# A change to a kernel

A Trainium2 kernel in raw Bass. Each change is traced through the code before it is run; then its result is given, and at the end why.

## The inputs

The reference program's inputs, by name, type and shape:

~~~text
x: float32 [3327, 128]
adj: float32 [3327, 3327]
L0_gnn_weight: float32 [256, 128]
L0_gnn_bias: float32 [128]
L0_ffn_hl_w: float32 [4, 32, 128]
L0_ffn_hl_b: float32 [4, 32]
L0_ffn_wq: float32 [4, 4, 32, 32]
L0_ffn_wk: float32 [4, 32, 32]
L0_ffn_wv: float32 [4, 32, 32]
L0_ffn_gate_w: float32 [4, 4, 128]
L0_ffn_gate_b: float32 [4, 4]
L0_ffn_ln_g: float32 [32]
L0_ffn_ln_b: float32 [32]
L0_ffn_fc1_w: float32 [32, 32]
L0_ffn_fc1_b: float32 [32]
L0_ffn_fc2_w: float32 [32, 32]
L0_ffn_fc2_b: float32 [32]
L0_ffn_fnorm_g: float32 [32]
L0_ffn_fnorm_b: float32 [32]
L0_ffn_fgate_w: float32 [4, 128]
L1_gnn_W1: float32 [128, 16]
L1_gnn_W2: float32 [16, 128, 128]
L1_gnn_b: float32 [16, 128]
L1_ffn_router_w: float32 [32, 128]
L1_ffn_router_b: float32 [32]
L1_ffn_W1: float32 [32, 128, 32]
L1_ffn_b1: float32 [32, 32]
L1_ffn_W2: float32 [32, 32, 128]
L1_ffn_b2: float32 [32, 128]
~~~

## The kernel

This version passes the check below. Parts that the changes do not touch are left out, as marked.

~~~python
from contextlib import ExitStack
import concourse.bass as bass
from concourse import mybir
ALU = mybir.AluOpType
ACT = mybir.ActivationFunctionType
X = mybir.AxisListType.X
F32 = mybir.dt.float32
F32R = mybir.dt.float32r
BF16 = mybir.dt.bfloat16
U32 = mybir.dt.uint32
P = 128
N = 3327
NT = -(-N // P)
NP = NT * P
D = 128
QT = 4
BLK = QT * P
NB = NT // QT
LT = NT - NB * QT
NH, NE, HD = 4, 4, 32
# ... lines 21 to 48 left out
    views, at = {}, 0
# ... lines 50 to 53 left out
def wait(eng, sem, value):
    if not isinstance(value, int) or value > 0:
        eng.wait_ge(sem, value)
class Links:
    def __init__(self, eng, sem, start=0, spare=None):
        self.eng, self.sem, self.start, self.n, self.spare = eng, sem, start, 0, spare
    def __call__(self, ins, apart=False):
        self.n += 1
        ins.then_inc(self.sem, 1)
        self.eng.wait_ge(self.sem, self.start + self.n)
# ... lines 64 to 67 left out
def layernorm_head(dve, link, src, cen, sq, stat, width, eps, std_asked):
# ... lines 69 to 74 left out
    dve.tensor_scalar(s1, s1, 1.0 / width, eps, ALU.mult, ALU.add).then_inc(std_asked, 1)
# ... lines 76 to 79 left out
def gnn0_program(nc, x_in, adj_main, adj_last, pack_in, xres, xn, sxT, kst, vals):
    with ExitStack() as ctx:
        sb = lambda name, shape, dt=F32: ctx.enter_context(nc.sbuf_tensor(f"g_{name}", shape, dt))
        ps = lambda name: ctx.enter_context(nc.psum_tensor(f"gp_{name}", [P, 512], F32))
        sem = lambda name: ctx.enter_context(nc.semaphore(f"g_{name}"))
# ... lines 85 to 89 left out
        st, spare = sb("st", [P, 2, 7]), sb("spare", [1, 1])
# ... lines 91 to 94 left out
        x_landed, pack_landed = sem("x_landed"), sem("pack_landed")
        adj_landed = [sem(f"adj_landed{i}") for i in range(len(PIECES))]
        (adj_used, links, var_ready, std_ready, xn_ready, xn_staged, near_copied, xn_turned, xnT_copied, h_ready,
         x_updated, row_ready, row_turned, hT_ready, sx_summed, sx_ready, k_summed, k_high_ready, k_ready,
         v_summed, v_ready) = (sem(x) for x in (
# ... lines 100 to 111 left out
        def _(sp):
            sp.dma_start(xres[:], x_in.rearrange("(t p) d -> p t d", p=P)).then_inc(x_landed, 16)
            sp.dma_start(wp[:], pack_in).then_inc(pack_landed, 16)
            def load(b, width, src):
                for i, (k0, k1) in enumerate(PIECES):
                    wait(sp, adj_used, len(PIECES) * (b - 1) + i + 1)
# ... lines 118 to 123 left out
        def _(dve):
            link = Links(dve, links)
            dve.wait_ge(x_landed, 16)
            for g, (t0, t1) in enumerate(FIRST):
# ... lines 128 to 130 left out
                dve.wait_ge(std_ready, g + 1)
# ... lines 132 to 134 left out
            def body(b, nt):
# ... lines 136 to 139 left out
                dve.scalar_tensor_tensor(xb, ps_h[:, 0:width].rearrange("p (t d) -> p t d", d=D), 0.0, xb,
                                         ALU.max, ALU.add).then_inc(x_updated, 1)
# ... lines 142 to 145 left out
                dve.wait_ge(std_ready, len(FIRST) + b + 1)
# ... lines 147 to 155 left out
        def _(act):
            for g, (t0, t1) in enumerate(FIRST):
                act.wait_ge(var_ready, g + 1)
                act.activation(st[:, 0, 0:t1 - t0], st[:, 1, 0:t1 - t0], ACT.Sqrt).then_inc(std_ready, 1)
            def sums(b, nt):
                width = nt * P
                act.wait_ge(adj_used, len(PIECES) * (b + 1))
                wait(act, h_ready, b)
                act.copy(near[:, 0:width], ps_near[:, 0:width]).then_inc(near_copied, 1)
                act.wait_ge(xn_turned, b + 1)
                act.copy(xnT[:, 0:width], ps_v[:, 0:width]).then_inc(xnT_copied, 1)
            def keys(b, nt):
                width = nt * P
                act.wait_ge(var_ready, len(FIRST) + b + 1)
                act.activation(st[:, 0, 0:nt], st[:, 1, 0:nt], ACT.Sqrt).then_inc(std_ready, 1)
# ... lines 171 to 175 left out
                act.copy(sxT[:, bass.ds(b * BLK, width)], sxb[:, 0:width]).then_inc(sx_ready, 1)
# ... lines 177 to 191 left out
        def _(pool):
            def stage(b, nt):
                pool.wait_ge(xn_ready, len(FIRST))
                wait(pool, xn_turned, b)
# ... lines 196 to 198 left out
        def _(pe):
            pe.wait_ge(pack_landed, 16)
            def piece(b, nt, i):
# ... lines 202 to 204 left out
                if i == 0:
                    wait(pe, near_copied, b)
# ... lines 207 to 210 left out
            def turn_xn(b, nt):
                pe.wait_ge(xn_staged, b + 1)
                wait(pe, v_ready, b)
# ... lines 214 to 216 left out
            def layer(b, nt):
                pe.wait_ge(near_copied, b + 1)
                pe.wait_ge(xnT_copied, b + 1)
                wait(pe, sx_ready, 2 * b)
# ... lines 221 to 235 left out
            def keys(b, nt):
                pe.wait_ge(sx_ready, 2 * b + 1)
                wait(pe, k_ready, NH * b)
# ... lines 239 to 245 left out
            def sums_beside(b, nt, b0, nt0):
# ... lines 247 to 251 left out
                keys(b0, nt0)
# ... lines 253 to 259 left out
            with pe.Fori(1, NB) as b:
                sums_beside(b, QT, b - 1, QT)
            sums_beside(NB, LT, NB - 1, QT)
            turn_row(NB, LT)
            project(NB, LT)
            keys(NB, LT)
def attention_program(nc, pack_in, sxT, kst, vals, rsum, o_scratch, prefetch):
    with ExitStack() as ctx:
        sb = lambda name, shape, dt=F32: ctx.enter_context(nc.sbuf_tensor(f"a_{name}", shape, dt))
        sem = lambda name: ctx.enter_context(nc.semaphore(f"a_{name}"))
# ... lines 270 to 272 left out
        kstat, vstat = sb("kstat", [P, BLK], F32R), sb("vstat", [P, QT, HD])
        qst = [sb(f"qst{i}", [P, NE, BLK], F32R) for i in range(2)]
        probs = [sb(f"probs{i}", [P, NE, BLK]) for i in range(QT)]
        pair_sum = [sb(f"pair_sum{i}", [P, NE, BLK]) for i in range(2)]
        m, m_chunk, m2 = sb("m", [P, 16]), sb("m_chunk", [P, 16]), sb("m2", [P, 16, 2])
        spare, zeros = sb("spare", [1, 1]), sb("zeros", [P, BLK], BF16)
        nothing = sb("nothing", [P, 1])
        o_tile, l_tile = [sb(f"o_tile{i}", [P, BLK]) for i in range(2)], sb("l_tile", [P, BLK])
        ps_slot = [ctx.enter_context(nc.psum_tensor(f"ap_slot{i}", [P, 512], F32)) for i in range(2)]
        ps_score = [ctx.enter_context(nc.psum_tensor(f"ap_score{i}", [P, 2, 512], F32)) for i in range(2)]
        ps_o = ctx.enter_context(nc.psum_tensor("ap_o", [P, 512], F32))
        ps_l = ctx.enter_context(nc.psum_tensor("ap_l", [P, 512], F32))
        pack_landed, masks_ready, m_cleared = sem("pack_landed"), sem("masks_ready"), sem("m_cleared")
        slot_ready, slot_free, q_high_ready, chunk_merged, max_half, max_split = (
# ... lines 287 to 293 stand in the diff
        block = ctx.enter_context(nc.Block())
        def keys_before(b, nt, n):
            return 8 * b * (b + 1) + n * (QT * b + nt)
        def chunks_before(b, n):
            return 2 * b * (b + 1) + n * (b + 1)
        def diagonal_groups(nt):
            groups = []
            for j in range(nt):
                together = BLK // P // (j + 1)
                groups += [(j, e, together) for e in range(0, NE, together)]
            return groups
        def first_slot(b):
            diagonal = len(diagonal_groups(QT))
            if first(b):
                return Slot(diagonal + 3, (diagonal + 3) % 2)
            last = diagonal - len(diagonal_groups(LT)) + (QT - LT) * NE * NB if isinstance(b, int) and b == NB else 0
            return Slot(2 + diagonal + 32 * b * b + (4 * diagonal - 4) * b - last, diagonal % 2)
        class Slot:
            def __init__(self, at, odd):
                self.at, self.odd = at, odd
            def take(self):
                at, odd = self.at, self.odd
                self.at, self.odd = at + 1, 1 - odd
                return at, ps_slot[odd]
            def jump(self, at):
                self.at = at
        def first(b):
            return isinstance(b, int) and b == 0
        def following(b, nt, next_nt, n, far=1):
# ... lines 323 to 325 left out
        def preceding(b, nt, n):
            if n > 0:
                return b, nt, n - 1
            return None if first(b) else (b - 1, QT, NH - 1)
        def for_blocks(eng, body):
            body(0, QT, QT)
            with eng.Fori(1, NB - 1) as b:
                body(b, QT, QT)
            body(NB - 1, QT, LT)
            body(NB, LT, 0)
        @block.sync
        def _(sp):
# ... lines 338 to 341 left out
                    sp.wait_ge(o_copied, NH * b + n + 1)
                    sp.dma_start(o_scratch[bass.ds(b, 1), :, n, 0:nt * P].rearrange("o p s -> (o p) s"),
                                 o_tile[n % 2][:, 0:nt * P]).then_inc(o_stored[n % 2], 16)
            for_blocks(sp, body)
            for stored in o_stored:
# ... lines 347 to 370 stand in the diff
            pool.wait_ge(masks_ready, 1)
            for_blocks(pool, body)
        @block.scalar
        def _(act):
            def stage_keys(n, first_tile, tiles, keys):
                wait(act, scores_ready, 2 * keys)
                act.copy(kstat[:, 0:tiles * P], kst[:, n, bass.ds(first_tile * P, tiles * P)]).then_inc(keys_staged, 1)
            def stage_values(n, first_tile, tiles, keys):
                wait(act, o_summed, keys)
                act.copy(vstat[:, 0:tiles, :], vals[:, bass.ds(first_tile, tiles), n * HD:(n + 1) * HD])\
                    .then_inc(vals_staged, 1)
            def queries(unit, slot):
                b, nt, n = unit
                s, to = slot.take()
                act.wait_ge(slot_ready, s + 1)
                for e in range(NE):
                    act.activation(qst[n % 2][0:HD, e, 0:nt * P], to[e * HD:(e + 1) * HD, 0:nt * P], ACT.Copy,
                                   scale=SCORE_SCALE).then_inc(q_high_ready, 1)
                act.wait_ge(q_high_ready, NE * (NH * b + n + 1))
# ... lines 390 to 396 stand in the diff
                for i in range(tiles):
                    wait(act, pair_added[i // 2], chunk_at)
                    for p in range(2):
                        act.wait_ge(scores_ready, 2 * (keys + i) + p + 1)
# ... lines 401 to 407 stand in the diff
                width = nt * P
                for n in range(NH):
                    keys, chunks = keys_before(b, nt, n), chunks_before(b, n)
                    ahead, before = following(b, nt, next_nt, n), preceding(b, nt, n)
                    far = following(b, nt, next_nt, n, 2)
                    if ahead:
                        for _ in diagonal_groups(ahead[1]):
                            slot.take()
                        slot.jump(slot.at + NE * ahead[1] * ahead[0])
                    if before:
                        slot.take()
                    chunk(n, b * QT, nt, keys, chunks, True, width, before)
                    if not first(b):
                        with act.Fori(0, b) as c:
                            at = keys + nt + QT * c
                            stage_keys(n, c * QT, QT, at)
                            chunk(n, c * QT, QT, at, chunks + 1 + c, False, width, None)
# ... lines 425 to 427 left out
                    wait(act, o_stored[n % 2], 16 * (NH // 2 * b + n // 2))
# ... lines 429 to 439 left out
            copy_sums((NB, LT, NH - 1))
        @block.vector
        def _(dve):
            dve.memset(m[:], 0.0).then_inc(m_cleared, 1)
            dve.memset(nothing[:], 0.0).then_inc(masks_ready, 1)
            dve.memset(zeros[:], 0.0).then_inc(masks_ready, 1)
            dve.memset(m_chunk[:], 0.0).then_inc(chunk_merged, 1)
# ... lines 447 to 450 left out
            def queries(unit, at, frees):
                b, nt, n = unit
                for e in range(NE):
                    if e == 0:
                        dve.wait_ge(q_high_ready, NE * (NH * b + n + 1))
                    last = dve.scalar_tensor_tensor(qst[n % 2][2 * HD:3 * HD, e, 0:nt * P], at[e * HD:(e + 1) * HD, 0:nt * P],
                                                    SCORE_SCALE, qst[n % 2][0:HD, e, 0:nt * P].bitcast(F32),
                                                    ALU.mult, ALU.subtract)
                last.then_inc(slot_free, frees)
            def maxima(slot, to, groups, width=None):
                for j, e, together in groups:
                    s, at = slot.take()
                    keys = width or (j + 1) * P
                    dve.wait_ge(slot_ready, s + 1)
                    dve.tensor_reduce(to[:].rearrange("p (e j) -> p e j", j=QT)[:, e:e + together, j],
                                      at[:, 0:together * keys].rearrange("p (e s) -> p e s", s=keys), X, ALU.max)\
                        .then_inc(slot_free, 1)
            def diagonal_maxima(unit, slot):
# ... lines 469 to 478 stand in the diff
                b, nt, n = unit
                dve.wait_ge(slot_free, slot.at)
                wait(dve, chunk_merged, 2 * b * (b - 1) + (n + 1) * b + 1)
                dve.tensor_scalar(m2[:, :, 0].bitcast(F32R), m[:], -1.0, None, ALU.mult).then_inc(max_half, 1)
                dve.wait_ge(max_half, NH * b + n + 1)
# ... lines 484 to 488 left out
                shape = [HD, 2, nt, P]
                for pair in (slice(0, 2), slice(2, 4)):
                    rows = qst[n % 2][3 * HD:, pair, 0:nt * P].rearrange("r e (j s) -> r e j s", s=P)
                    mine = w["sel"][3 * HD:].rearrange("r (e j) -> r e j", j=QT)[:, pair, 0:nt].unsqueeze(3).to_broadcast(shape)
                    dve.tensor_tensor(rows, at[3 * HD:, 0:P].unsqueeze(1).unsqueeze(1).to_broadcast(shape), mine,
# ... lines 494 to 499 left out
            def invert_sums(unit, slot):
                b, nt, n = unit
                s, at = slot.take()
                dve.wait_ge(slot_ready, s + 1)
                if not isinstance(b, int):
                    dve.memset(spare[:], 0.0)
# ... lines 506 to 517 stand in the diff
                            chunk_maxima(ahead, slot, 0)
# ... lines 519 to 531 stand in the diff
            slot = Slot(0, 0)
            queries((0, QT, 0), slot.take()[1], 1)
            diagonal_maxima((0, QT, 0), slot)
# ... lines 535 to 540 stand in the diff
            pe.wait_ge(pack_landed, 16)
            pe.wait_ge(masks_ready, 5)
            def queries(unit, slot):
                b, nt, n = unit
                s, to = slot.take()
                wait(pe, slot_free, s - 1)
                pe.matmul(to[:, 0:nt * P], w["wq"][:, n * P:(n + 1) * P], sxT[:, bass.ds(b * BLK, nt * P)],
                          start=True, stop=True).then_inc(slot_ready, 1)
            def for_max(unit, slot, j, first_e, together, c):
                b, nt, n = unit
                s, to = slot.take()
                wait(pe, slot_free, s - 1)
                diagonal = c is None
                width = (j + 1) * P if diagonal else BLK
                for i in range(together):
                    at = i * width
                    last = pe.matmul(to[:, at:at + width], qst[n % 2][0:3 * HD, first_e + i, j * P:(j + 1) * P],
                                     kst[0:3 * HD, n, bass.ds((b if diagonal else c) * BLK, width)], start=True, stop=True)
                    if diagonal:
# ... lines 560 to 562 left out
            def scores(n, keys, i, p, cols, diagonal):
                wait(pe, probs_ready, 2 * (keys + i - 1) + p + 1)
                for e in range(2):
                    last = pe.matmul(ps_score[p][:, e, cols], kstat[:, i * P:(i + 1) * P],
                                     qst[n % 2][:, 2 * p + e, cols], start=True, stop=True)
                    if diagonal:
                        last = pe.matmul(ps_score[p][:, e, cols.start:cols.start + P], ident16[:], mask_cols[:],
                                         start=False, stop=True, skip_group_check=True)
                last.then_inc(scores_ready, 1)
            def outputs(keys, i, cols, start):
                pe.wait_ge(probs_ready, 2 * (keys + i) + 2)
                for e in range(NE):
# ... lines 575 to 589 stand in the diff
                b, nt, n = unit
                s, to = slot.take()
                wait(pe, slot_free, s - 1)
                pe.wait_ge(l_copied, NH * b + n + 1)
                for j in range(nt):
                    last = pe.matmul(to[:, j * NE:(j + 1) * NE], l_tile[:, j * P:(j + 1) * P], w["first_rows"],
                                     start=True, stop=True)
                last.then_inc(slot_ready, 1)
            def chunk(unit, slot, ahead, maxima, before, keys, chunk_at, tiles, diagonal, queries_at=None):
                b, nt, n = unit
                width = nt * P
                cols = [slice(i * P if diagonal else 0, width) for i in range(tiles)]
                asks = diagonal and ahead is not None
                per = -(-len(maxima) // (tiles - asks))
                left, places = list(maxima), 0
                def some_maxima(share=1, last=False):
                    nonlocal places
                    places += share
                    if diagonal:
                        done = at * per + (per if last else per // 4 * (places - tile_places))
                    else:
                        done = places * len(maxima) // 16
                    count = max(0, done - (len(maxima) - len(left)))
                    for one in left[:count]:
                        for_max(ahead, slot, *one)
                    del left[:count]
                pe.wait_ge(keys_staged, chunk_at + 1)
                for i in range(tiles):
                    at, tile_places = i - asks, places
                    if diagonal and i == 0:
                        pe.wait_ge(shifted, 2 * (NH * b + n) + 1)
                    scores(n, keys, i, 0, cols[i], diagonal)
                    if i == 1 and asks:
                        pe.wait_ge(slot_free, queries_at)
                        pe.wait_ge(q_repeated, NH * ahead[0] + ahead[2] + 1)
                    if at >= 0:
                        some_maxima()
                    if diagonal and i == 0:
                        pe.wait_ge(shifted, 2 * (NH * b + n) + 2)
# ... lines 629 to 639 stand in the diff
                        if diagonal:
                            wait(pe, o_copied, NH * b + n)
# ... lines 642 to 648 stand in the diff
                assert not left
                if diagonal:
                    if before:
                        turn_sums(before, slot)
                    zero_sums()
            def turn_max(unit, slot):
                b, nt, n = unit
                s, to = slot.take()
                pe.wait_ge(max_split, NH * b + n + 1)
                wait(pe, slot_free, s - 1)
                pe.matmul(to[3 * HD:, 0:P], m2[:].rearrange("p g h -> p (g h)"), w["ident"], start=True, stop=True)\
                    .then_inc(slot_ready, 1)
            def body(b, nt, next_nt):
                slot = first_slot(b)
                for n in range(NH):
                    unit = (b, nt, n)
                    keys, chunks = keys_before(b, nt, n), chunks_before(b, n)
                    ahead, before = following(b, nt, next_nt, n), preceding(b, nt, n)
                    each, diagonal, queries_at = [], [], slot.at
                    if ahead:
                        each = [(j, e, 1) for j in range(ahead[1]) for e in range(NE)]
                        diagonal = [(*group, None) for group in diagonal_groups(ahead[1])]
                        if ahead[2] == 0:
                            diagonal += [(*one, b) for one in each]
                    chunk(unit, slot, ahead, diagonal, before, keys, chunks, nt, True, queries_at)
                    if not first(b):
                        start = slot.at
                        with pe.Fori(0, b) as c:
                            slot.jump(start + len(each) * c)
                            chunk(unit, slot, ahead, [(*one, c) for one in each], None,
                                  keys + nt + QT * c, chunks + 1 + c, QT, False)
                        slot.jump(start + len(each) * b)
# ... lines 681 to 686 left out
            slot, unit = Slot(0, 0), (0, QT, 0)
            queries(unit, slot)
            pe.wait_ge(slot_free, slot.at)
            pe.wait_ge(q_repeated, 1)
            for group in diagonal_groups(QT):
                for_max(unit, slot, *group, None)
            queries((0, QT, 1), slot)
            turn_max(unit, slot)
# ... lines 695 to 702 stand in the diff
        sb = lambda name, shape, dt=F32: ctx.enter_context(nc.sbuf_tensor(f"p_{name}", shape, dt))
        ps = lambda name: ctx.enter_context(nc.psum_tensor(f"pp_{name}", [P, 512], F32))
        sem = lambda name: ctx.enter_context(nc.semaphore(f"p_{name}"))
        w = pack_views(wp, PACK_POST)
        o_in, onT = sb("o_in", [P, NH, BLK]), sb("onT", [P, NH, BLK])
        sxb, turnT, hT, nodeT = sb("sxb", [P, BLK]), sb("turnT", [P, BLK]), sb("hT", [P, BLK]), sb("nodeT", [NODE_K, BLK])
        h, cen, sq = (sb(n, [P, QT, D]) for n in ("h", "cen", "sq"))
        fh, fcen, fsq, relu, nz, row = (sb(n, [P, QT, D]) for n in ("fh", "fcen", "fsq", "relu", "nz", "row"))
        st, fst = sb("st", [P, 2, QT * NH]), sb("fst", [P, 2, QT * NH])
# ... lines 712 to 717 left out
        links, flinks, z_links = sem("links"), sem("flinks"), sem("z_links")
        (o_landed, sx_staged, sx_spread, masked, gates_ready, gates_read, outs_ready, out0_mixed, sx_turned,
         exp_asked, exp_ready, fexp_asked, fexp_ready, var_ready, std_ready, fvar_ready, fstd_ready, mixed,
         row_ready, turned, turn_copied, fc_ready, fgate_ready, node_ready, nodeT_ready,
         node_copied, nb_ready, nb_copied, z_ready, z_scaled, z_summed) = (sem(x) for x in (
            "o_landed", "sx_staged", "sx_spread", "masked", "gates_ready", "gates_read", "outs_ready", "out0_mixed",
            "sx_turned", "exp_asked", "exp_ready", "fexp_asked", "fexp_ready", "var_ready", "std_ready",
# ... lines 725 to 730 left out
        def heads_view(tile, nt):
            return tile[:, 0:nt, :].rearrange("p t (n d) -> p (t n) d", d=HD)
        def run(eng, step):
# ... lines 734 to 737 left out
            with eng.Fori(3, NB - 1) as b:
                step((b, QT), (b - 1, QT), (b - 2, QT), (b + 1, QT))
            step((NB - 1, QT), (NB - 2, QT), (NB - 3, QT), (NB, LT))
            step((NB, LT), (NB - 1, QT), (NB - 2, QT), None)
            step(None, (NB, LT), (NB - 1, QT), None)
            step(None, None, (NB, LT), None)
        @block.sync
        def _(sp):
            def step(mix, ffn, zsum, ahead):
                if ahead:
                    b, nt = ahead
                    wait(sp, masked, NH * b)
# ... lines 750 to 754 left out
        def _(pool):
            def sum_z(b, nt):
                for j in range(nt):
# ... lines 758 to 761 left out
                    while width > D:
                        link(pool.tensor_tensor(terms[:, 0:width], terms[:, 0:width], terms[:, width:2 * width], ALU.add))
                        width //= 2
                    pool.tensor_tensor(z[:, bass.ds(b * QT + j, 1), :].rearrange("p o f -> p (o f)"),
                                       terms[:, 0:D], terms[:, D:2 * D], ALU.add).then_inc(z_summed, 1)
            with pool.Fori(0, NB) as b:
                sum_z(b, QT)
            sum_z(NB, LT)
        @block.scalar
        def _(act):
            def scale_z(zsum, first, last):
                if not zsum:
                    return
                b, nt = zsum
                for s in range(first, min(last, 4 * nt)):
                    j, q = s // 4, s % 4
                    act.wait_ge(z_ready, 16 * b + s + 1)
                    if q == 0:
                        wait(act, z_summed, QT * b + j - 1)
# ... lines 781 to 785 left out
            def root(stat, count, asked, ready, value):
                act.wait_ge(asked, value)
                act.activation(stat[:, 0, 0:count], stat[:, 1, 0:count], ACT.Sqrt).then_inc(ready, 1)
# ... lines 789 to 795 left out
            def step(mix, ffn, zsum, ahead):
                if zsum:
                    zb, znt = zsum
                    turn(zsum, 4, hT)
# ... lines 800 to 803 left out
                if zsum:
# ... lines 805 to 807 left out
                if mix:
                    b, nt = mix
                    exponent(gate[:, 0:nt * NH, :], exp_asked, exp_ready, b)
                scale_z(zsum, 0, 2)
                if ffn:
                    fb, fnt = ffn
                    turn(ffn, 2, turnT)
                    scale_z(zsum, 2, 4)
                if ahead:
# ... lines 817 to 827 stand in the diff
                    scale_z(zsum, 9, 10)
                    exponent(fgate[:, 0:fnt, :], fexp_asked, fexp_ready, fb)
                    scale_z(zsum, 10, 14)
                    root(fst, fnt, fvar_ready, fstd_ready, 2 * fb + 2)
                    scale_z(zsum, 14, 16)
                if zsum and not ffn:
                    scale_z(zsum, 2, 16)
# ... lines 835 to 837 left out
        def _(dve):
            dve.wait_ge(pack_landed, 16)
            def softmax_top(link, g, top, total, read, asked):
# ... lines 841 to 843 left out
                dve.tensor_tensor(g, g, top.unsqueeze(2).to_broadcast(shape), ALU.subtract).then_inc(asked, 1)
            def softmax_rest(link, g, total):
                link(dve.tensor_reduce(total, g, X, ALU.add))
                link(dve.reciprocal(total, total))
                link(dve.tensor_tensor(g, g, total.unsqueeze(2).to_broadcast(list(g.shape)), ALU.mult))
            def layernorm_rest(link, to, cen, stat, affine=None):
# ... lines 850 to 852 left out
                if affine:
                    link(last)
                    link(dve.tensor_tensor(to, to, w[affine[0]].unsqueeze(1).to_broadcast(shape), ALU.mult))
                    last = dve.tensor_tensor(to, to, w[affine[1]].unsqueeze(1).to_broadcast(shape), ALU.add)
                return last
            class Mix:
                def __init__(self, b, nt):
# ... lines 860 to 863 left out
                    self.stat = (st[:, 0, 0:self.groups], st[:, 1, 0:self.groups])
# ... lines 865 to 871 left out
                def gates(self):
# ... lines 873 to 875 left out
                    dve.tensor_tensor(terms, bank[3][:, 0:groups * NE * NE].rearrange("p (g o e) -> p g o e", o=NE, e=NE),
                                      self.rs.unsqueeze(2).to_broadcast([P, groups, NE, NE]), ALU.mult).then_inc(gates_read, 1)
                    dve.wait_ge(gates_read, b + 1)
                    link.apart()
                    link(dve.tensor_reduce(self.g, terms, X, ALU.add))
                    gb = w["gate_b"].rearrange("p (n e) -> p n e", e=NE).unsqueeze(1).to_broadcast([P, nt, NH, NE])
                    with_heads = lambda g: g.rearrange("p (t n) e -> p t n e", n=NH)
                    softmax_top(link, self.g, gtop[:, 0:groups], self.total,
                                lambda g: dve.tensor_tensor(with_heads(g), with_heads(g), gb, ALU.add), exp_asked)
# ... lines 885 to 888 left out
                def mix(self):
                    b, nt, link = self.b, self.nt, self.link
                    dve.wait_ge(outs_ready, b + 1)
                    for j in range(nt):
                        shape = [P, NH * NE, HD]
                        gs = gate[:, j * NH:(j + 1) * NH, :].rearrange("p n e -> p (n e)").unsqueeze(2).to_broadcast(shape)
                        last = dve.tensor_tensor(prod[:, j, :].rearrange("p (g d) -> p g d", d=HD),
                                                 bank[j][:].rearrange("p (g d) -> p g d", d=HD), gs, ALU.mult)
# ... lines 897 to 902 left out
                def layernorm_asked(self):
                    b, nt, link = self.b, self.nt, self.link
                    dve.wait_ge(sx_turned, b + 1)
                    dve.tensor_tensor(h[:, 0:nt, :], row_view(bank[0], nt), h[:, 0:nt, :], ALU.add).then_inc(mixed, 1)
                    dve.wait_ge(mixed, b + 1)
                    layernorm_head(dve, link, self.hv, heads_view(cen, nt), heads_view(sq, nt), self.stat, HD,
                                   HEAD_LN_EPS, var_ready)
                def layernorm_rest(self):
                    b, nt, link = self.b, self.nt, self.link
                    dve.wait_ge(std_ready, b + 1)
# ... lines 913 to 917 left out
            class FeedForward:
# ... lines 919 to 931 left out
                def layernorm_asked(self):
                    b, nt, link = self.b, self.nt, self.link
                    dve.wait_ge(fc_ready, 2 * b + 2)
                    link(dve.tensor_tensor(nz[:, 0:nt, :], row_view(ps_out, nt), nz[:, 0:nt, :], ALU.mult))
                    link(dve.tensor_tensor(fh[:, 0:nt, :], fh[:, 0:nt, :], nz[:, 0:nt, :], ALU.add))
                    layernorm_head(dve, link, self.hv, heads_view(fcen, nt), heads_view(fsq, nt), self.stat, HD,
                                   HEAD_LN_EPS, fvar_ready)
# ... lines 939 to 946 left out
                def update(self):
# ... lines 948 to 950 left out
                    fg = self.g.rearrange("p t n -> p (t n)").unsqueeze(2).to_broadcast([P, self.groups, HD])
                    link(dve.tensor_tensor(heads_view(fcen, nt), self.hv, fg, ALU.mult))
                    link(dve.tensor_tensor(self.xb, self.xb, fcen[:, 0:nt, :], ALU.add), apart=True)
# ... lines 954 to 962 left out
            def step(mix, ffn, zsum, ahead):
                m = Mix(*mix) if mix else None
# ... lines 965 to 967 left out
                if zsum:
                    factors(*zsum)
                if f:
                    f.relu()
                if m:
# ... lines 973 to 982 stand in the diff
                    Mix(*ahead).mask()
                if f:
                    f.gates()
                    f.update()
                    f.row()
# ... lines 988 to 991 left out
        def _(pe):
            pe.wait_ge(pack_landed, 16)
            def turn(b, nt, i, src):
                pe.wait_ge(row_ready, 4 * b + i)
                if i == 1:
                    wait(pe, node_copied, b)
# ... lines 998 to 1000 left out
            def z_products(zsum, first, last):
                if not zsum:
                    return
                b, nt = zsum
                for s in range(first, min(last, 4 * nt)):
                    j, q = s // 4, s % 4
                    wait(pe, z_scaled, 16 * b + s - 1)
                    pe.matmul(ps_z[q % 2][:], hT[:, j * P:(j + 1) * P], w["node_w2"][:, q * 512:(q + 1) * 512],
                              start=True, stop=True).then_inc(z_ready, 1)
            def spread_sx(b, nt):
                pe.wait_ge(sx_staged, b + 1)
                wait(pe, mixed, b)
# ... lines 1013 to 1023 left out
            def turn_outs(b, nt, tiles):
                for j in tiles:
# ... lines 1026 to 1028 left out
                if nt - 1 in tiles:
# ... lines 1030 to 1036 left out
            def fc(b, nt, layer):
                pe.wait_ge(turn_copied, 4 * b + layer)
                if layer == 1:
                    wait(pe, nb_copied, b)
# ... lines 1041 to 1064 left out
            def step(mix, ffn, zsum, ahead):
                if zsum:
                    turn(*zsum, 4, row)
                    graph_inputs(*zsum)
                if ffn:
                    turn(*ffn, 1, fh)
                if zsum:
                    node_bias(*zsum)
                if ffn:
                    fc(*ffn, 1)
                if mix and mix[1] == QT:
                    pe.wait_ge(gates_read, mix[0] + 1)
                    turn_outs(*mix, (3,))
                z_products(zsum, 0, 2)
                if ffn:
# ... lines 1080 to 1089 stand in the diff
                if ffn:
                    z_products(zsum, 6, 9)
                    turn(*ffn, 3, fh)
                    z_products(zsum, 9, 10)
                    head_gates(*ffn)
                    z_products(zsum, 10, 14)
# ... lines 1096 to 1099 left out
                z_products(zsum, 14 if ffn else 2, 16)
            run(pe, step)
def moe_program(nc, adj_main, adj_last, pack_landed, adj_landed, wp, adj, out, xres, z, nb):
    with ExitStack() as ctx:
        sb = lambda name, shape, dt=F32: ctx.enter_context(nc.sbuf_tensor(f"m_{name}", shape, dt))
        ps = lambda name: ctx.enter_context(nc.psum_tensor(f"mp_{name}", [P, 512], F32))
        sem = lambda name: ctx.enter_context(nc.semaphore(f"m_{name}"))
        w = pack_views(wp, PACK_MOE)
        near, hT, ohT = sb("near", [P, BLK]), sb("hT", [P, BLK]), sb("ohT", [ME, BLK])
        ohT16, rep16 = sb("ohT16", [ME, BLK], BF16), sb("rep16", [ME, ME * MH], BF16)
        x3, h, cen, sq, out_tile = (sb(n, [P, QT, D]) for n in ("x3", "h", "cen", "sq", "out"))
        st, spare = sb("st", [P, 2, QT]), sb("spare", [1, 1])
        logits, onehot = sb("logits", [P, QT, ME]), sb("onehot", [P, QT, ME])
        top, where, expert = sb("top", [P, QT, 8]), sb("where", [P, QT, 8], U32), sb("expert", [P, QT])
        hid, hsel = sb("hid", [P, EC, BLK]), sb("hsel", [P, EC, BLK])
        ps_near, ps_turn, ps_logits, ps_out = ps("near"), ps("turn"), ps("logits"), ps("out")
        ps_hid, ps_sel = [ps(f"hid{i}") for i in range(2)], [ps(f"sel{i}") for i in range(2)]
        (adj_used, near_copied, near_turned, links, var_ready, std_ready, h_ready, h_turned, hT_ready,
         logits_ready, logits_read, onehot_ready, onehot_turned, ohT_ready, rep_ready, hid_ready, hid_relu,
         sel_ready, hid_chosen, out_ready, out_added, out_stored) = (sem(n) for n in (
            "adj_used", "near_copied", "near_turned", "links", "var_ready", "std_ready", "h_ready", "h_turned",
# ... lines 1121 to 1124 left out
        def run(eng, step):
# ... lines 1126 to 1128 left out
            with eng.Fori(3, NB) as b:
                step((b, QT), (b - 1, QT), (b - 2, QT))
            step((NB, LT), (NB - 1, QT), (NB - 2, QT))
            step(None, (NB, LT), (NB - 1, QT))
            step(None, None, (NB, LT))
        @block.sync
        def _(sp):
            def step(products, choice, final):
                if products and not (isinstance(products[0], int) and products[0] == 0):
                    b, nt = products
                    src = adj_last if isinstance(b, int) and b == NB else (
                        adj_main[bass.ds(b, 1)].rearrange("o p k m -> (o p) k m"))
                    for i, (k0, k1) in enumerate(PIECES):
                        wait(sp, adj_used, len(PIECES) * (b - 1) + i + 1)
# ... lines 1143 to 1149 left out
            sp.wait_ge(out_stored, 16 * (NB + 1))
        @block.vector
        def _(dve):
            dve.wait_ge(pack_landed, 16)
            dve.tensor_copy(rep16[:], w["rep"]).then_inc(rep_ready, 1)
            def choose(b, nt):
                link = Links(dve, links, b * LINKS, spare[:])
                tiles = slice(0, nt)
                rows = bass.ds(b * QT, nt)
                stat = (st[:, 0, tiles], st[:, 1, tiles])
# ... lines 1160 to 1166 left out
                dve.wait_ge(std_ready, b + 1)
                rstd = layernorm_tail(dve, link, cen, stat, shape)
                dve.tensor_tensor(h[:, tiles, :], cen[:, tiles, :], rstd, ALU.mult).then_inc(h_ready, 1)
# ... lines 1170 to 1191 left out
            def finish(b, nt):
                dve.wait_ge(out_ready, b + 1)
                wait(dve, out_stored, 16 * b)
                dve.scalar_tensor_tensor(out_tile[:, 0:nt, :], ps_out[:, 0:nt * D].rearrange("p (t d) -> p t d", d=D),
                                         0.0, x3[:, 0:nt, :], ALU.max, ALU.add).then_inc(out_added, 1)
# ... lines 1197 to 1204 left out
        def _(act):
            def step(products, choice, final):
                if choice:
                    b, nt = choice
                    width = nt * P
                    act.wait_ge(var_ready, b + 1)
                    act.activation(st[:, 0, 0:nt], st[:, 1, 0:nt], ACT.Sqrt).then_inc(std_ready, 1)
# ... lines 1212 to 1227 left out
        def _(pe):
# ... lines 1229 to 1232 left out
            def near_rows(b, nt):
                pe.wait_ge(near_copied, b + 1)
                wait(pe, ohT_ready, 2 * b)
# ... lines 1236 to 1250 left out
            def hidden(b, nt, c):
                wait(pe, hid_relu, b * EC + c - 1)
# ... lines 1253 to 1259 left out
            def select(b, nt, c):
                if c == 0:
                    pe.wait_ge(ohT_ready, 2 * b + 1)
                wait(pe, hid_chosen, b * EC + c - 1)
                pe.matmul(ps_sel[c % 2][:, 0:nt * P], rep16[:, c * P:(c + 1) * P], ohT16[:, 0:nt * P],
                          start=True, stop=True).then_inc(sel_ready, 1)
            def expert_out(b, nt):
                pe.wait_ge(hid_chosen, (b + 1) * EC)
                pe.wait_ge(ohT_ready, 2 * b + 2)
                wait(pe, out_added, b)
# ... lines 1270 to 1274 left out
            def adj_products(products, first, last):
# ... lines 1276 to 1278 left out
                for i, (k0, k1) in enumerate(PIECES):
                    for k in range(max(k0, first), min(k1, last)):
                        if k == k0:
                            pe.wait_ge(adj_landed[i], 16 * (b + 1))
                        if k == 0:
                            wait(pe, near_copied, b)
# ... lines 1285 to 1311 left out
def model_program(nc, x_in, adj_main, adj_last, pack_gnn0, pack_att, pack_post, pack_moe, o_scratch, out):
    with ExitStack() as ctx:
        rows = lambda ctx, name, width=D: ctx.enter_context(nc.sbuf_tensor(name, [P, NT, width], F32))
        pack = lambda ctx, name, columns: ctx.enter_context(nc.sbuf_tensor(name, [P, pack_width(columns)], F32))
        sem = lambda name: ctx.enter_context(nc.semaphore(name))
        post_landed, moe_landed = sem("pack_post_landed"), sem("pack_moe_landed")
        adj_landed = [sem(f"moe_adj_landed{i}") for i in range(len(PIECES))]
# ... lines 1319 to 1338 left out
    packed, at = np.zeros((P, pack_width(pack)), np.float32), 0
# ... lines 1340 to 1376 left out
    after = np.triu(np.ones((P, P), np.float32), 1) * np.float32(MASKED)
# ... lines 1378 to 1413 left out
~~~

## The check

Each version is built for the chip and then run in the instruction-level simulator with its race detector on. The run must end, and the outputs must be finite and agree with the reference within bounds. A version can fail by a data race, a semaphore race, a deadlock, NaN or inf, wrong values, a read of memory that it has not written, or a refusal by the build. The simulator fills memory that was never written with NaN and refuses most reads of bytes that still belong to an earlier tile.

## Change 1, to the kernel above

~~~diff
--- before.py
+++ after.py
@@ -287,7 +287,8 @@
             sem(x) for x in ("slot_ready", "slot_free", "q_high_ready", "chunk_merged", "max_half", "max_split"))
         keys_staged, vals_staged, scores_ready, probs_ready, o_summed = (
             sem(x) for x in ("keys_staged", "vals_staged", "scores_ready", "probs_ready", "o_summed"))
-        pair_added, l_summed = ([sem(f"{x}{i}") for i in range(2)] for x in ("pair_added", "l_summed"))
+        pair_added = [sem(f"pair_added{i}") for i in range(2)]
+        half_added, l_summed = [sem(f"half_added{i}") for i in range(2)], sem("l_summed")
         shifted, q_repeated = sem("shifted"), sem("q_repeated")
         pair_cleared = sem("pair_cleared")
         o_copied, l_copied, o_stored = sem("o_copied"), sem("l_copied"), [sem(f"o_stored{i}") for i in range(2)]
@@ -347,24 +348,33 @@
                 sp.wait_ge(stored, 16 * (NH // 2) * (NB + 1))
         @block.gpsimd
         def _(pool):
-            def chunk(keys, chunk_at, tiles, diagonal, width):
+            def both_pairs(chunk_at):
+                pool.wait_ge(pair_added[1], chunk_at + 1)
+                both = pair_sum[1][:, 0:2, :]
+                pool.tensor_tensor(both, pair_sum[0][:, 0:2, :], both, ALU.add).then_inc(half_added[0], 1)
+            def chunk(keys, chunk_at, tiles, diagonal, width, clears=None):
                 for g in range(2):
                     even, odd = 2 * g, 2 * g + 1
-                    wait(pool, l_summed[g], chunk_at)
-                    if even >= tiles:
+                    for held in ((*half_added,), (l_summed,))[g]:
+                        wait(pool, held, chunk_at)
+                    if even < tiles:
+                        pool.wait_ge(probs_ready, 2 * (keys + odd) + 2)
+                        first = odd * P if diagonal else 0
+                        if diagonal:
+                            alone = probs[even][:, :, even * P:odd * P]
+                            pool.tensor_tensor(pair_sum[g][:, :, even * P:odd * P], alone,
+                                               nothing[:].unsqueeze(2).to_broadcast([P, NE, P]), ALU.add)
+                        pool.tensor_tensor(pair_sum[g][:, :, first:width], probs[even][:, :, first:width],
+                                           probs[odd][:, :, first:width], ALU.add).then_inc(pair_added[g], 1)
+                    else:
                         pool.nop().then_inc(pair_added[g], 1)
-                        continue
-                    pool.wait_ge(probs_ready, 2 * (keys + odd) + 2)
-                    first = odd * P if diagonal else 0
-                    if diagonal:
-                        alone = probs[even][:, :, even * P:odd * P]
-                        pool.tensor_tensor(pair_sum[g][:, :, even * P:odd * P], alone, nothing[:].unsqueeze(2).to_broadcast([P, NE, P]), ALU.add)
-                    pool.tensor_tensor(pair_sum[g][:, :, first:width], probs[even][:, :, first:width],
-                                       probs[odd][:, :, first:width], ALU.add).then_inc(pair_added[g], 1)
+                if clears is not None:
+                    pool.wait_ge(pair_cleared, clears)
+                both_pairs(chunk_at)
             def body(b, nt, next_nt):
                 for n in range(NH):
                     keys, chunks = keys_before(b, nt, n), chunks_before(b, n)
-                    chunk(keys, chunks, nt, True, nt * P)
+                    chunk(keys, chunks, nt, True, nt * P, NH * b + n + 1)
                     if not first(b):
                         with pool.Fori(0, b) as c:
                             chunk(keys + nt + QT * c, chunks + 1 + c, QT, False, nt * P)
@@ -390,7 +400,7 @@
                 act.copy(qst[n % 2][HD:2 * HD, :, 0:nt * P], qst[n % 2][0:HD, :, 0:nt * P]).then_inc(q_repeated, 1)
             def copy_sums(unit):
                 b, nt, n = unit
-                act.wait_ge(l_summed[1], chunks_before(b, n + 1))
+                act.wait_ge(l_summed, chunks_before(b, n + 1))
                 act.copy(l_tile[:, 0:nt * P], ps_l[:, 0:nt * P]).then_inc(l_copied, 1)
             def chunk(n, first_tile, tiles, keys, chunk_at, diagonal, width, before):
                 stage_values(n, first_tile, tiles, keys)
@@ -401,7 +411,7 @@
                         cols = slice(i * P if diagonal else 0, width)
                         act.activation(probs[i][:, 2 * p:2 * p + 2, cols], ps_score[p][:, :, cols], ACT.Exp)\
                             .then_inc(probs_ready, 1)
-                    if i == min(2, tiles - 1) and before:
+                    if i == tiles - 1 and before:
                         copy_sums(before)
             def body(b, nt, next_nt):
                 slot = first_slot(b)
@@ -469,10 +479,18 @@
                 b, nt, n = unit
                 wait(dve, max_split, NH * b + n)
                 maxima(slot, m, diagonal_groups(nt))
-            def chunk_maxima(unit, slot, c):
+            def both_pairs(chunks):
+                dve.wait_ge(pair_added[1], chunks)
+                both = pair_sum[1][:, 2:4, :]
+                dve.tensor_tensor(both, pair_sum[0][:, 2:4, :], both, ALU.add).then_inc(half_added[1], 1)
+            def chunk_maxima(unit, slot, c, chunks=None):
                 b, nt, n = unit
                 dve.wait_ge(chunk_merged, 2 * b * (b - 1) + n * b + 1 + c)
-                maxima(slot, m_chunk, [(j, e, 1) for j in range(nt) for e in range(NE)], BLK)
+                each = [(j, e, 1) for j in range(nt) for e in range(NE)]
+                maxima(slot, m_chunk, each[:len(each) // 2], BLK)
+                if chunks is not None:
+                    both_pairs(chunks)
+                maxima(slot, m_chunk, each[len(each) // 2:], BLK)
                 dve.wait_ge(slot_free, slot.at)
                 dve.tensor_tensor(m[:], m[:], m_chunk[:], ALU.max).then_inc(chunk_merged, 1)
             def shift(unit, slot, far):
@@ -506,12 +524,15 @@
                 dve.reciprocal(rsum[:, bass.ds(b * QT, nt), n * NE:(n + 1) * NE],
                                at[:, 0:nt * NE].rearrange("p (t e) -> p t e", e=NE)).then_inc(slot_free, 1)
             def clear(b, nt, n):
-                wait(dve, l_summed[1], chunks_before(b, n))
+                wait(dve, l_summed, chunks_before(b, n))
                 dve.memset(pair_sum[1][:, :, 0:2 * P], 0.0).then_inc(pair_cleared, 1)
             def body(b, nt, next_nt):
                 slot = first_slot(b)
                 for n in range(NH):
                     ahead, before = following(b, nt, next_nt, n), preceding(b, nt, n)
+                    chunks = chunks_before(b, n)
+                    if before:
+                        both_pairs(chunks)
                     if ahead:
                         diagonal_maxima(ahead, slot)
                         if ahead[2] == 0:
@@ -519,13 +540,17 @@
                     clear(b, nt, n)
                     if before:
                         invert_sums(before, slot)
-                    if ahead and not first(b):
+                    if not first(b):
                         start = slot.at
                         with dve.Fori(0, b) as c:
-                            slot.jump(start + NE * ahead[1] * c)
-                            at_chunk = c if ahead[2] else c + 1
-                            chunk_maxima(ahead, slot, at_chunk)
-                        slot.jump(start + NE * ahead[1] * b)
+                            if ahead:
+                                slot.jump(start + NE * ahead[1] * c)
+                                at_chunk = c if ahead[2] else c + 1
+                                chunk_maxima(ahead, slot, at_chunk, chunks + 1 + c)
+                            else:
+                                both_pairs(chunks + 1 + c)
+                        if ahead:
+                            slot.jump(start + NE * ahead[1] * b)
                     if ahead:
                         shift(ahead, slot, following(b, nt, next_nt, n, 2))
                 return slot
@@ -535,6 +560,7 @@
             shift((0, QT, 0), slot, (0, QT, 1))
             ends = []
             for_blocks(dve, lambda *block: ends.append(body(*block)))
+            both_pairs(chunks_before(NB, NH))
             invert_sums((NB, LT, NH - 1), ends[-1])
         @block.tensor
         def _(pe):
@@ -575,15 +601,14 @@
                     last = pe.matmul(ps_o[e * HD:(e + 1) * HD, cols], vstat[:, i, :], probs[i][:, e, cols],
                                      start=start, stop=True, skip_group_check=True)
                 last.then_inc(o_summed, 1)
-            def sums(g, chunks, unit):
+            def sums(chunks, unit):
                 b, nt, n = unit
-                pe.wait_ge(pair_added[g], chunks)
-                if g == 1:
-                    pe.wait_ge(pair_cleared, NH * b + n + 1)
+                for half in half_added:
+                    pe.wait_ge(half, chunks)
                 for e in range(NE):
-                    last = pe.matmul(ps_l[e * HD:(e + 1) * HD, 0:nt * P], w["ones32"], pair_sum[g][:, e, 0:nt * P],
+                    last = pe.matmul(ps_l[e * HD:(e + 1) * HD, 0:nt * P], w["ones32"], pair_sum[1][:, e, 0:nt * P],
                                      start=False, stop=True, skip_group_check=True)
-                last.then_inc(l_summed[g], 1)
+                last.then_inc(l_summed, 1)
             def zero_sums():
                 pe.matmul(ps_l[:], zeros[:, 0:P], zeros[:], start=True, stop=True, skip_group_check=True)
             def turn_sums(unit, slot):
@@ -629,11 +654,9 @@
                     scores(n, keys, i, 1, cols[i], diagonal)
                     if at >= 0:
                         some_maxima()
-                    if i == 0 and (before or not diagonal):
-                        sums(0, chunk_at, before or unit)
-                    if i == min(2, tiles - 1) and (before or not diagonal):
-                        sums(1, chunk_at, before or unit)
-                    if at >= 0 and (diagonal or i == 2):
+                    if i == tiles - 1 and (before or not diagonal):
+                        sums(chunk_at, before or unit)
+                    if at >= 0 and (diagonal or i == QT - 1):
                         some_maxima(1 if diagonal else 2)
                     if i == 1:
                         pe.wait_ge(vals_staged, chunk_at + 1)
@@ -642,7 +665,7 @@
                     if i > 0:
                         outputs(keys, i - 1, cols[i - 1], diagonal and i == 1)
                     if at >= 0:
-                        some_maxima(2 if i == tiles - 1 else 1, last=True)
+                        some_maxima(1 if diagonal else (0, 1, 2, 2)[i], last=True)
                 outputs(keys, tiles - 1, cols[tiles - 1], diagonal and tiles == 1)
                 if not diagonal:
                     some_maxima()
@@ -695,8 +718,7 @@
             ends = []
             for_blocks(pe, lambda *block: ends.append(body(*block)))
             last = (NB, LT, NH - 1)
-            for g in range(2):
-                sums(g, chunks_before(NB, NH), last)
+            sums(chunks_before(NB, NH), last)
             turn_sums(last, ends[-1])
 def post_program(nc, pack_landed, wp, o_scratch, xres, sxT, rsum, z, nb, prefetch):
     with ExitStack() as ctx:
@@ -817,11 +839,11 @@
                     ab, ant = ahead
                     wait(act, sx_turned, ab)
                     act.copy(sxb[:, 0:ant * P], sxT[:, bass.ds(ab * BLK, ant * P)]).then_inc(sx_staged, 1)
-                if mix:
-                    root(st, nt * NH, var_ready, std_ready, b + 1)
                 if ffn:
                     root(fst, fnt * NH, fvar_ready, fstd_ready, 2 * fb + 1)
                     scale_z(zsum, 4, 5)
+                if mix:
+                    root(st, nt * NH, var_ready, std_ready, b + 1)
                 if ffn:
                     scale_z(zsum, 5, 9)
                     turn(ffn, 3, turnT)
@@ -973,10 +995,10 @@
                     m.weights()
                 if m:
                     m.mix()
+                if f:
+                    f.layernorm_asked()
                 if m:
                     m.layernorm_asked()
-                if f:
-                    f.layernorm_asked()
                 if f:
                     f.layernorm_rest()
                 if ahead:
@@ -1080,10 +1102,10 @@
                     turn(*ffn, 2, relu)
                     z_products(zsum, 2, 3)
                     fc(*ffn, 2)
+                    z_products(zsum, 3, 4)
                 if mix:
                     turn_sx(*mix)
                 if ffn:
-                    z_products(zsum, 3, 4)
                     z_products(zsum, 4, 6)
                 if ahead:
                     spread_sx(*ahead)
~~~

### Trace

1. The hunks, in order.
 - `l_summed` becomes one semaphore, and `half_added[0..1]` is new.
 - Pool `chunk` loses its `continue`. Its g=0 wait becomes both `half_added`, and its g=1 wait becomes `l_summed`. It gains a `pair_cleared` wait and `both_pairs` over heads 0:2 of `pair_sum`.
 - ACT `copy_sums` waits the new `l_summed` and moves to `i == tiles - 1`.
 - DVE gains `both_pairs` over heads 2:4, called between halves of `chunk_maxima`, at the start of a unit, in a new `else` loop, and after the last block.
 - PE `sums` reads only `pair_sum[1]`, waits both halves, and runs once at `i == tiles - 1`. The shares of `some_maxima` change.
 - The post program swaps the two layernorm requests, the two `Sqrt` roots, and `z_products(3, 4)` with `turn_sx`.

2. Constants: NT=26, NB=6, LT=2. `chunks_before(b, n)` = 2b(b+1)+n(b+1): for b=1, n=0 it is 4. For b=6 it is 84+7n, so unit (6,2,0) has its diagonal chunk at 84 and its other chunks at 85..90. `chunks_before(6, 4)` = 112, the final `both_pairs` and `sums` value.

3. Does each semaphore reach its waits? Pool adds one to `half_added[0]` per chunk. DVE adds one to `half_added[1]` per chunk: `both_pairs(chunks)` for the last chunk of the previous unit, and `chunks + 1 + c` in the loop. In unit (1,QT,0) with chunks=4, the values are 4 and then 5; unit (1,QT,1) starts with 6. The last unit (6,2,3) has chunks=105: 105, then 106..111 in the `else` loop, then 112. The counts close.

4. Can PE and DVE block each other in an off-diagonal chunk? PE `sums` at i=3 waits `half_added[1]`, which DVE gives after half of the maxima. PE places before it are 1,2,2; 3,4,5; 6,7,9; 10,11. At place 11 PE has issued 11*16//16=11 of 16, and DVE needs 8. With 8 maxima it is 11*8//16=5, and DVE needs 4. Afterwards 13, 15, and the final call make 16, so `assert not left` holds. `(0, 1, 2, 2)[i]` is indexed only with QT tiles.

5. Diagonal chunk: PE waits at i=tiles-1 for the previous chunk's halves. DVE runs `both_pairs(chunks)` first in the unit and needs only Pool's earlier adds, whose probabilities were already scored. `clear` waits `l_summed` ≥ chunks after all diagonal maxima are served, and nothing before PE's `sums` needs `clear`. Pool's `pair_cleared` wait gates `half_added[0]` for this chunk, needed only later. `copy_sums` follows ACT's last exponent, and PE issues `sums` after its last scores. No cycle appears.

6. Buffer reuse with QT tiles: Pool's g=0 write waits both halves of the previous chunk, so both readers of `pair_sum[0]` are finished. Its g=1 write waits `l_summed`, so PE has read `pair_sum[1]`. The columns 2P:4P that Pool writes and 0:2P that DVE clears are disjoint. `pair_added[1]` comes from Pool's g=1 `tensor_tensor`, issued after the g=0 one on the FIFO queue, and each core handles its own partitions in sequence. This closes for four tiles.

7. Does it close with two tiles? In unit (6,2,n) the diagonal chunk has even=2, tiles=2, so g=1 executes `pool.nop().then_inc(pair_added[g], 1)`. The g=0 instruction before it is the `tensor_tensor` writing `pair_sum[0][:, :, P:2P]`, with `.then_inc(pair_added[0], 1)`. The PSUM page of the Trainium skill says that a nop is a sequencer instruction and its increment may fire while the preceding engine instruction is still in flight; it is no completion signal.

8. DVE in unit (6,2,0), c=0, runs `dve.wait_ge(pair_added[1], chunks)` with 85 and reads `pair_sum[0][:, 2:4, :]`. The 85th increment is that nop's. Nothing in `both_pairs` waits `pair_added[0]`, which the g=0 add raises. The nop is preceded by a wait on `l_summed` ≥ 84, which concerns the previous chunk only. So DVE's read of `pair_sum[0]` has no ordering after Pool's write of it. The old PE code waited `pair_added[0]` before reading `pair_sum[0]`, so there the nop guarded no data of g=0.

9. Might another path order it? ACT's `wait(act, pair_added[i // 2], chunk_at)` for i=0 in chunk 85 does wait `pair_added[0]` ≥ 85, and PE's next scores depend on ACT. The maxima that DVE takes first (4 when the next unit has LT tiles) are issued by PE among scores of chunk 85. PE scores for i=1 wait `probs_ready` of i=0, so the later maxima may inherit an order. Places reach 5 at the end of i=1, giving 2 maxima; place 6 comes at i=2 after scores that wait on probabilities of i=1. The fourth maximum falls at place 8 or later, i=2, so for n=0..2 this chain does cover Pool's g=0 add. Step 8 is corrected: those units are ordered for DVE by the chain.

10. Unit (6,2,3) has no `ahead`, so no maxima stand in front: the `else` branch runs `both_pairs(chunks + 1 + c)`, first value 106. DVE before it does `both_pairs(105)`, `clear`, and `invert_sums` of (6,2,2). That last waits `slot_ready` from `turn_sums`, at the end of PE's diagonal chunk, after `outputs` has waited this chunk's `probs_ready`. That orders the probabilities, not Pool's sum of them. Pool's g=0 add of chunk 105 and DVE's read of `pair_sum[0]` are therefore unordered.

11. The same place has a second hazard. `clear` writes `pair_sum[1][:, :, 0:2P]` by a DVE memset that raises `pair_cleared`. DVE's `both_pairs(106)` reads and rewrites those columns without waiting `pair_cleared`; the only wait, `pair_added[1]`, is raised by Pool before Pool waits `pair_cleared`. The VectorE page says that the drain does not make a same-engine read-after-write safe. In other units the `max_half` wait in `shift` or the slot chain covers the memset; here only a reciprocal lies between.

12. Pool's own `both_pairs` in every (6,2,n) diagonal chunk waits `pair_added[1]` from the nop and `pair_cleared` from DVE, and then reads `pair_sum[0]`, written by its preceding add. No completion of that add is waited for either, so units n=0..2 already expose a read-after-write on Pool.

13. Post program: DVE's feed-forward request needs `fc_ready`, and PE issues `fc(*ffn, 2)` before `turn_sx`. ACT's root order follows DVE's new order. `scale_z(4, 5)` needs product 4, which PE issues after `turn_sx`, fed by `m.mix()` earlier on DVE. Product 5 waits 4 scaled results, already given. No cycle shows.

14. Ranking: the run proceeds cleanly through the four-tile blocks. In block 6 the nop's increment stands for the g=0 sum, first for Pool's own add and then for DVE's in the last unit, where the cleared columns are unguarded too. The values might still come out right by timing, but a race detector should report unordered accesses to `pair_sum`. The forecast is a data race.

Verdict before the run: it fails with a data race (chance of passing: 14 in 100).

### Result

The version failed with a data race.

~~~text
RaceCondition: Single-core race (core 0)
READ(a_pair_sum0) without proper synchronization with prior op WRITE(a_pair_sum0) which is Pool instruction #313, but this READ is only synchronized with Pool instructions through #312.
Prior Instruction I-1329 :  PL TensorTensor wait:S[a_probs_ready]>=676 out=[dt.float32@a_pair_sum0_set:[[2048, 128], [512, 4], [1, 128]]] in=[dt.float32@a_probs0_set:[[2048, 128], [512, 4], [1, 128]], dt.float32@a_nothing_set:[[1, 128], [0, 4], [0, 128]]] op=AluOpType.add 
Current Instruction I-1335 :  PL TensorTensor wait:S[a_pair_added1]>=85 out=[dt.float32@a_pair_sum1_set:[[2048, 128], [1, 1024]]] in=[dt.float32@a_pair_sum0_set:[[2048, 128], [1, 1024]], dt.float32@a_pair_sum1_set:[[2048, 128], [1, 1024]]] op=AluOpType.add  update:S[a_half_added0]++1
~~~

## Trying a fix

Step 12 found it, in unit (6,2,0): I-1329 (Pool #313, `a_probs_ready` 676 = 2*(336+1)+2) writes `pair_sum[0]`; I-1335 reads it behind `a_pair_added1` 85, the nop's count. Steps 10 and 11 name DVE's like gaps; each reader needs `pair_added[0]`, and `clear` its own completion.

~~~diff
--- before.py
+++ after.py
@@ -350,5 +350,6 @@
         def _(pool):
             def both_pairs(chunk_at):
-                pool.wait_ge(pair_added[1], chunk_at + 1)
+                for added in pair_added:
+                    pool.wait_ge(added, chunk_at + 1)
                 both = pair_sum[1][:, 0:2, :]
                 pool.tensor_tensor(both, pair_sum[0][:, 0:2, :], both, ALU.add).then_inc(half_added[0], 1)
@@ -481,5 +482,6 @@
                 maxima(slot, m, diagonal_groups(nt))
             def both_pairs(chunks):
-                dve.wait_ge(pair_added[1], chunks)
+                for added in pair_added:
+                    dve.wait_ge(added, chunks)
                 both = pair_sum[1][:, 2:4, :]
                 dve.tensor_tensor(both, pair_sum[0][:, 2:4, :], both, ALU.add).then_inc(half_added[1], 1)
@@ -527,4 +529,5 @@
                 wait(dve, l_summed, chunks_before(b, n))
                 dve.memset(pair_sum[1][:, :, 0:2 * P], 0.0).then_inc(pair_cleared, 1)
+                dve.wait_ge(pair_cleared, NH * b + n + 1)
             def body(b, nt, next_nt):
                 slot = first_slot(b)
~~~

Both adders now wait for the g=0 add itself, and DVE's memset completes before its next add. The next `pair_added[0]` increment follows both `half_added` counts, hence both new waits; Pool's g=0 add precedes its nop, so no cycle appears. The memset wait needs only DVE. The remaining risk is the post program's reordering, which rests partly on left-out lines and may hide a second fault. A pass is more likely than not. Chance of passing: 77 in 100.

The patched version passed the check.

The pass confirms that the waits close the reported pair and that the post-program order also holds; the patched version was not run on a chip. The patch cures the fault and keeps the whole change. In units (6, 2, 0) to (6, 2, 2) DVE was already ordered through ACT, as step 9 shows, so DVE's new wait for `pair_added[0]` is needed only in unit (6, 2, 3). The wait in `clear` holds DVE in every unit, though step 11 needs it only in (6,2,3). No run tested the three hunks alone.

## Why change 1 failed

The message shows that the wait for `a_pair_added1` at 85 orders the read only after Pool instructions through #312, which leaves out the add #313. Step 7 gives the rule behind it: a nop's increment can fire while earlier engine work is in flight, so it does not show that the adds before it have completed. With four tiles a later Pool add raises `pair_added[1]`. Before the change, `sums(0, ...)` waited `pair_added[0]` itself.

Chip harm from the reported pair is unclear. Both adds start at partition 0, so each core reads its own partitions, and the hazard that the Trainium skill's GPSIMD page describes is a read of what a different core wrote. The DVE read in unit (6, 2, 3) crosses engines on the nop's signal and could be stale.

The trace in hindsight. Step 12 decided it, and steps 2 and 7 supplied chunk 84 and the nop. Step 8's "has no ordering" was false for unit (6, 2, 0), and step 9 corrected it: the fourth maximum comes at place 9, after the i=2 scores. Step 7 named only the second g=0 add; the message names the `alone` add before it.

The result settles the Pool pair. The DVE read in unit (6, 2, 3) and its missing `pair_cleared` wait (steps 10 and 11) are in no message. By the code they are likely real for the race detector, and the patched version closes both without testing either alone. On the chip the reciprocal between the memset and the read may already hide the second, because one intervening DVE operation removed such stale reads where they were measured. Step 13 leaned partly on left-out lines; the patched version keeps those post-program edits and passes.

To carry over. When a new reader of two buffers waits only on the later buffer's semaphore, check every branch that raises it. Where a branch raises it from a nop with neither a wait that covers the earlier engine write nor an explicit drain before it on that engine, that count says nothing about that write; the reader can then wait for the earlier buffer's own semaphore or rely on another chain of waits that covers that write, as in step 9.
